# A change to a kernel

A Trainium2 kernel in raw Bass. Each change is traced through the code before it is run; then its result is given, and at the end why.

## The inputs

The reference program's inputs, by name, type and shape:

~~~text
x: float32 [1, 4096, 512]
ctx_1024: float32 [1, 3202, 512]
itok_BxS2_4_31999: int32 [1, 3202]
ctxb_2048x64: float32 [1, 3202, 64]
L0_xattn_A: float32 [64, 64]
L0_xattn_Bmat: float32 [512, 64]
L0_xattn_Cmat: float32 [64, 512]
L0_xattn_W_in: float32 [512, 512]
L0_xattn_b_in: float32 [512]
L0_xattn_W_qkv: float32 [1536, 512]
L0_xattn_b_qkv: float32 [1536]
L0_xattn_W_o: float32 [512, 512]
L0_xattn_b_o: float32 [512]
L0_xattn_W_prog: float32 [512, 64]
L0_xattn_b_prog: float32 [512]
L0_xattn_g1: float32 [512]
L0_xattn_beta1: float32 [512]
L0_xattn_g2: float32 [512]
L0_xattn_beta2: float32 [512]
~~~

## The kernel

This version passes the check below. Parts that the changes do not touch are left out, as marked.

~~~python
from contextlib import ExitStack
import concourse.bass as bass
from concourse import mybir
F32 = mybir.dt.float32
F32R = mybir.dt.float32r
I32 = mybir.dt.int32
ALU = mybir.AluOpType
ACT = mybir.ActivationFunctionType
AX_X = mybir.AxisListType.X
P = 128
T = 4096
KEYS = 3202
# ... lines 13 to 17 left out
HD = H // NH
SD = 64
EPS = 1e-5
SCALE = HD ** -0.5
GT = 2
GW = GT * P
X_G = T // GW
C_G = KPAD // GW
NG = X_G + C_G
# ... lines 27 to 29 left out
LN_SLOTS = 6
# ... lines 31 to 33 left out
BLOCKS = T // QB
# ... lines 35 to 41 left out
M_FIRST = NM + 2 * M_LEAD
def maxima_of(u, j):
    if u == 0:
        first, last = M_FIRST * j // NJ, M_FIRST * (j + 1) // NJ
    else:
        first = M_FIRST + 2 * (NJ * (u - 1) + j)
        last = first + 2
    return [(i // NM + 1, i % NM) for i in range(first, min(last, NM * (UNITS - 1)))]
def turn_step(u):
    return NJ - M_LEAD if u else NM * NJ // M_FIRST + 1
PAIR_ORDER = [2, 3, 0, 1]
K_PARTS = 4
A_TILES = [1, 5, 9, 13, 17, 21, 24]
B_TILES = [3, 7, 11, 15, 19]
P_TILES = [t for t in range(NT) if t not in A_TILES + B_TILES]
P_SUMS = len(P_TILES) + 1
PT_SLOTS = 6
def added(u, t):
    return u > 0 and t % 2 == 1
def tiles_added(u):
# ... lines 62 to 67 stand in the diff
    if value > 0:
        eng.wait_ge(sem, value)
def projected(n):
    return 4 * (n + 1) if n < X_G else 4 * X_G + 6 * (n + 1 - X_G)
def x_slot(n):
    return n % X_SLOTS if n < NG - 1 else (NG - 1 - 4) % X_SLOTS
def x_before(n):
    return n - X_SLOTS if n < NG - 1 else n - 4
def x_turn(n):
    return sum(x_slot(m) == x_slot(n) for m in range(n + 1))
def unit(w):
    return w % BLOCKS, PAIR_ORDER[w // BLOCKS]
def k_slot(w):
    return PAIRS - 2 + w // BLOCKS % 2
def p_sum(u, t):
    return P_SUMS * u + P_TILES.index(t) + 1
def a_sum(u, t):
    return 16 * ((len(A_TILES) + 1) * (u // 2) + A_TILES.index(t) + 1)
def b_sum(u, t):
    return 16 * (len(B_TILES) * u + B_TILES.index(t) + 1)
def build(nc, x, ctx, ctxb, w_qkv_t, w_o_t, w_in, bmat, w_prog_t, a_t, cmat, cols, bo_rows, b_prog, out):
    es = ExitStack()
    with es:
        base = -(-nc.sbuf_base // 32) * 32
        es.enter_context(nc.sbuf_tensor("arena", [P, 53200], F32))
        def at(name, shape, offset, dt=F32):
            return nc.alloc_sbuf_tensor_at(name, shape, dt, offset=base + 4 * offset)
        def sem(name):
            return es.enter_context(nc.semaphore(name))
# ... lines 97 to 100 left out
        o_scratch = nc.dram_tensor("o_scratch", [BLOCKS, 2, PAIRS, P, QB], F32).ap()
        VV = PAIRS * 2 * KPAD
        RR = VV + NT * H
# ... lines 104 to 113 left out
        n0 = at("n0", [P, 2, FC, GW], RR + 8192, F32R)
# ... lines 115 to 118 left out
        def q_stage(slot, lo):
            return kk[:, 1 + slot, lo, 0:FC * GW].rearrange("p (c k) -> p c k", c=FC)
# ... lines 121 to 149 left out
        ones = at("ones", [P, HD], RR + 12864)
        w_u = at("w_u", [P, FC, SD], RR + 12928)
        col = at("col", [P, 8, FC], RR + 13184)
        small = at("small", [P, 48], RR + 13216)
        stats = small[:, 0:12].rearrange("p (t s) -> p t s", t=GT)
        mv = small[:, 12:16].rearrange("p (t s) -> p t s", t=GT)
        ve = small[:, 16:18]
        yi = small[:, 18:20].bitcast(I32)
        ya = at("ya", [P, LN_SLOTS, GT], RR + 11776)
        yb = small[:, 24:26]
        nmr = at("nmr", [P, LN_SLOTS, GT], RR + 11792)
        cu = [small[0:SD, 30:31], small[SD:2 * SD, 30:31]]
        pad = small[:, 31:32]
        bqkv = small[:, 32:44].rearrange("p (w c) -> p w c", w=3)
        wo_raw = at("wo_raw", [P, FC, H], 10752)
        wo_hl = at("wo_hl", [P, 2, FC, H], 12800, F32R)
        og = at("og", [P, OG_SLOTS, 2, FC, GW], 6656, F32R)
        xb = at("xb", [P, 2, GT, H], 16896)
        bo = at("bo", [P, H], 18944)
# ... lines 169 to 175 stand in the diff
        s_all = at("s_all", [P, T], 6656)
        def x1(d):
            return x1_first[:, GT * d:GT * (d + 1)] if d < 10 else x1_last[:, GT * (d - 10):GT * (d - 9)]
        u_high = at("u_high", [P, T], RR)
        c1 = at("c1", [P, H], RR + 8192, F32R)
        c2 = at("c2", [P, H], RR + 8704, F32R)
        s1 = at("s1", [P, 2, GW], RR + 9216, F32R)
        s2 = at("s2", [P, 2, GW], RR + 9728, F32R)
        cb_sb = at("cb_sb", [P, NT, SD], RR + 4608)
        wp_sb = at("wp_sb", [SD, H], RR + 6272)
        bp = at("bp", [1, H], RR + 6784)
        cb_sum = at("cb_sum", [P, SD], RR + 7296)
        c_aug = at("c_aug", [SD + 1, H], RR + 7360)
        at_sb = at("at_sb", [P, SD], RR + 7872)
        mean = at("mean", [SD, 1], RR + 8000)
        flag_f = at("flag_f", [1, 2], RR + 8008)
        flag = at("flag", [1, 1], RR + 8016, I32)
# ... lines 193 to 203 stand in the diff
        ps = es.enter_context(nc.psum_tensor("ps", [P, 8, 512], F32))
        cols_loaded = sem("cols_loaded"); w_loaded = [sem("wq_loaded"), sem("wk_loaded"), sem("wv_loaded")]
        win_loaded = sem("win_loaded")
        consts = sem("consts"); ones_set = sem("ones_set")
        bias_mm = sem("bias_mm"); bias_ready = sem("bias_ready")
        wu_mm = sem("wu_mm"); wu_raw = sem("wu_raw"); cu_mm = sem("cu_mm"); wu_ready = sem("wu_ready")
        wq_hi = sem("wq_hi"); wq_lo = sem("wq_lo"); w_scaled = sem("w_scaled"); wkv_hi = sem("wkv_hi"); wkv_lo = sem("wkv_lo")
        xs_loaded = [sem(f"xs_loaded_{i}") for i in range(X_SLOTS)]
        ln_step = sem("ln_step"); ln_ready = sem("ln_ready"); normed = sem("normed"); turned = sem("turned")
        n_hi = sem("n_hi"); n_ready = sem("n_ready"); proj_done = sem("proj_done")
        q_hi = sem("q_hi"); q_ready = sem("q_ready"); q_stored = [sem("q_stored_0"), sem("q_stored_1")]
        k_stored = sem("k_stored"); k_loaded = sem("k_loaded")
        v_ready = sem("v_ready"); k_hi = sem("k_hi"); k_ready = sem("k_ready")
        qh_loaded = [sem(f"qh_loaded_{i}") for i in range(3)]; ql_loaded = [sem(f"ql_loaded_{i}") for i in range(2)]
        max_done = sem("max_done"); max_taken = sem("max_taken"); max_ready = sem("max_ready")
        max_turned = sem("max_turned"); shift_ready = sem("shift_ready")
        scored = sem("scored"); sh_stored = sem("sh_stored"); shb_loaded = sem("shb_loaded")
        shifted = sem("shifted"); exped = sem("exped"); pv_done = sem("pv_done")
        added_a = [sem("added_a_0"), sem("added_a_1")]; added_b = sem("added_b"); added_p = sem("added_p"); sum_spread = sem("sum_spread")
        den_taken = sem("den_taken"); den8_loaded = sem("den8_loaded"); rden_ready = sem("rden_ready")
        rden_stored = sem("rden_stored"); rdenb_loaded = sem("rdenb_loaded"); o_taken = sem("o_taken"); o_scaled = sem("o_scaled")
        o_hi = sem("o_hi"); o_lo = sem("o_lo"); o_stored = sem("o_stored")
        wo_loaded = sem("wo_loaded"); bo_loaded = sem("bo_loaded"); wo_hi = sem("wo_hi"); wo_lo = sem("wo_lo")
        bvb_ready = sem("bvb_ready"); bo_mm = sem("bo_mm"); bo_ready = sem("bo_ready")
        og_loaded = [sem(f"og_loaded_{i}") for i in range(OG_SLOTS)]; x2_loaded = [sem("x2_loaded_0"), sem("x2_loaded_1")]
        xb_ready = sem("xb_ready"); y_done = sem("y_done"); x1_ready = sem("x1_ready")
        ln2_ready = sem("ln2_ready"); normed2 = sem("normed2"); n2_turned = sem("n2_turned"); n2t_ready = sem("n2t_ready")
        u_done = sem("u_done"); u_ready = sem("u_ready")
        mod_loaded = sem("mod_loaded"); cb_summed = sem("cb_summed"); mean_mm = sem("mean_mm"); mean_ready = sem("mean_ready")
# ... lines 233 to 239 stand in the diff
        def halves(ap):
            return ap.rearrange("p (c k) -> p c k", c=2)
        def scan_halves():
            return ((h, slice(h * NCH // 2, (h + 1) * NCH // 2)) for h in (0, 1))
        @block.sync
        def _(sp):
            def load_xs(n):
                wait(sp, turned, 2 * (x_before(n) + 1))
                src = x.rearrange("(g t p) f -> g p t f", p=P, t=GT)[n] if n < X_G \
                    else ctx.rearrange("(g t p) f -> g p t f", p=P, t=GT)[n - X_G]
                sp.dma_start(xs(n)[:, :, :], src).then_inc(xs_loaded[x_slot(n)], 16)
            def store_q(n):
                sp.wait_ge(q_ready, FC * (n + 1))
                b, half = n // 2, n % 2
                for lo in (0, 1):
                    sp.dma_start(q_scratch[b, lo].rearrange("c p k -> p c k")[:, :, half * GW:(half + 1) * GW],
                                 q_stage(n % 2, lo).bitcast(F32)).then_inc(q_stored[n % 2], 16)
            def load_qh(w):
                b, p = unit(w)
# ... lines 259 to 262 left out
            def store_k(g):
                for p in (0, 1):
                    sp.wait_ge(k_ready, FC * g + (p + 1))
                    keys = slice(g * GW, (g + 1) * GW)
                    sp.dma_start(k_scratch[p][:, :, keys], kk[:, p, :, keys].bitcast(F32)).then_inc(k_stored, 16)
            def spread_shift(w):
# ... lines 269 to 271 left out
                wait(sp, shifted, tiles_added(w - 1))
# ... lines 273 to 278 left out
            def spread_rden(u):
# ... lines 280 to 282 left out
                wait(sp, o_scaled, u)
# ... lines 284 to 304 left out
            for n in range(X_SLOTS, NG):
                load_xs(n)
                if 0 <= n - X_SLOTS - 1 < X_G:
                    store_q(n - X_SLOTS - 1)
                if n == X_SLOTS + X_G + 1:
                    for half in (0, 1):
                        sp.wait_ge(q_stored[half], 32 * (X_G // 2))
                    load_qh(0)
                if n - X_SLOTS - 1 >= X_G:
                    store_k(n - X_SLOTS - 1 - X_G)
            for g in range(NG - X_SLOTS - 1 - X_G, C_G - 1):
# ... lines 316 to 325 left out
            def load_og(d):
                for lo in (0, 1):
                    src = o_scratch[d // 2, lo].rearrange("c p k -> p c k")[:, :, (d % 2) * GW:(d % 2 + 1) * GW]
                    sp.dma_start(og[:, d % OG_SLOTS, lo].bitcast(F32), src).then_inc(og_loaded[d % OG_SLOTS], 16)
# ... lines 330 to 333 left out
            for u in range(UNITS):
                wait(sp, scored, NT * u)
# ... lines 336 to 363 left out
            for d in range(2, X_G):
# ... lines 365 to 373 left out
                if d == 7:
# ... lines 375 to 378 left out
                    for half in (0, 1):
                        sp.dma_start(at_sb[half * SD:(half + 1) * SD, :], a_t).then_inc(mod_loaded, 16)
# ... lines 381 to 384 left out
            for d in range(X_G):
# ... lines 386 to 388 left out
            sp.wait_ge(stored, 16 * X_G)
        @block.gpsimd
        def _(pool):
# ... lines 392 to 395 left out
            nc.gpsimd.memset(ones[:, :], 1.0)
# ... lines 397 to 404 left out
            for w in (1, 2):
                pool.wait_ge(bias_mm, w + 1)
                for c in range(FC):
                    nc.gpsimd.tensor_scalar(w3[:, w, c], w3[:, w, c], g1[:, c:c + 1], None, ALU.mult)\
                        .then_inc(w_scaled, 1)
                for c in range(FC):
                    pool.wait_ge(wkv_hi, FC * (w - 1) + (c + 1))
                    nc.gpsimd.tensor_tensor(wkv[:, w - 1, 1, c], w3[:, w, c], wkv[:, w - 1, 0, c].bitcast(F32),
                                            ALU.subtract).then_inc(wkv_lo, 1)
# ... lines 414 to 417 left out
            def add_tile(u, t):
                n, acc = NT * u + t, accp[u % 2]
                pool.wait_ge(exped, n + 1)
                if t == 0:
                    wait(pool, added_a[u % 2], 16 * (len(A_TILES) + 1) * (u // 2))
                    nc.gpsimd.tensor_copy(acc[:, :], pt[n % PT_SLOTS][:, :]).then_inc(added_p, 1)
                else:
                    pool.wait_ge(added_p, p_sum(u, t) - 1)
                    nc.gpsimd.tensor_tensor(acc[:, :], acc[:, :], pt[n % PT_SLOTS][:, :], ALU.add).then_inc(added_p, 1)
            def send_a(u, t):
                n, acc = NT * u + t, acca[u % 2]
                pool.wait_ge(exped, n + 1)
                if t == A_TILES[0]:
                    wait(pool, sum_spread, u - 1)
                    nc.gpsimd.dma_start(acc[:, :], pt[n % PT_SLOTS][:, :]).then_inc(added_a[u % 2], 16)
                else:
                    pool.wait_ge(added_a[u % 2], a_sum(u, t) - 16)
                    nc.gpsimd.dma_start(acc[:, :], pt[n % PT_SLOTS][:, :], accum_op=ALU.add).then_inc(added_a[u % 2], 16)
            def send_b(u, t):
                n = NT * u + t
                pool.wait_ge(exped, n + 1)
                if t == B_TILES[0]:
                    wait(pool, added_p, P_SUMS * u)
                    nc.gpsimd.dma_start(accb[:, :], pt[n % PT_SLOTS][:, :]).then_inc(added_b, 16)
                else:
                    pool.wait_ge(added_b, b_sum(u, t) - 16)
                    nc.gpsimd.dma_start(accb[:, :], pt[n % PT_SLOTS][:, :], accum_op=ALU.add).then_inc(added_b, 16)
            def add_b(u):
# ... lines 446 to 448 left out
                nc.gpsimd.tensor_tensor(acc[:, :], acc[:, :], accb[:, :], ALU.add).then_inc(added_p, 1)
            def send_sum(u):
                pool.wait_ge(added_p, P_SUMS * (u + 1))
                pool.wait_ge(added_a[u % 2], a_sum(u, A_TILES[-1]))
                nc.gpsimd.dma_start(acca[u % 2][:, :], accp[u % 2][:, :], accum_op=ALU.add).then_inc(added_a[u % 2], 16)
            def scale_o(u):
                pool.wait_ge(rdenb_loaded, 32 * (u + 1))
                pool.wait_ge(o_taken, u + 1)
                nc.gpsimd.tensor_tensor(oraw[:, :], oraw[:, :], rdenb[:, :], ALU.mult).then_inc(o_scaled, 1)
            def low_o(u):
                pool.wait_ge(o_hi, u + 1)
                nc.gpsimd.tensor_tensor(ost[:, 1], oraw[:, :], ost[:, 0].bitcast(F32), ALU.subtract).then_inc(o_lo, 1)
            def add_bias(d):
                pool.wait_ge(x2_loaded[d % 2], 16 * (d // 2 + 1))
                for t in range(GT):
                    ins = nc.gpsimd.tensor_tensor(xb[:, d % 2, t], xb[:, d % 2, t], bo[:, :], ALU.add)
# ... lines 465 to 483 left out
            for d in range(2, X_G):
# ... lines 485 to 489 left out
            for d in range(X_G):
                pool.wait_ge(s_hi, d + 1)
                nc.gpsimd.tensor_tensor(s1[SD:2 * SD, d % 2], s_all[0:SD, d * GW:(d + 1) * GW],
                                        s1[0:SD, d % 2].bitcast(F32), ALU.subtract).then_inc(s_lo, 1)
        @block.scalar
        def _(act):
            def norm(n):
                act.wait_ge(ln_ready, n + 1)
                for t in range(GT):
                    ins = nc.scalar.activation(xs(n)[:, t], xs(n)[:, t], ACT.Identity,
                                               bias=nmr1[:, n // 2 % 2, n % 2 * GT + t:n % 2 * GT + t + 1],
                                               scale=ya1[:, n // 2 % 2, n % 2 * GT + t:n % 2 * GT + t + 1])
                ins.then_inc(normed, 1)
            def high_n(n):
                if n > 1:
                    act.wait_ge(proj_done, projected(n - 2))
                for k in (0, 1):
                    act.wait_ge(turned, 2 * n + (k + 1))
                    nc.scalar.activation(n_part(n % 2, 0)[:, 2 * k:2 * k + 2], halves(ps[:, k, :]), ACT.Copy)\
                        .then_inc(n_hi, 1)
            def high_q(n, chunks):
                wait(act, q_stored[n % 2], 32 * (n // 2))
                if n == 0:
                    act.wait_ge(bias_ready, 1)
                for c in chunks:
                    act.wait_ge(proj_done, projected(n - 1) + (c + 1))
                    nc.scalar.activation(q_stage(n % 2, 0)[:, c], ps[:, 2 + c, 0:GW], ACT.Identity,
                                         bias=bqkv[:, 0, c:c + 1]).then_inc(q_hi, 1)
            def take_v(g, t):
                act.wait_ge(proj_done, projected(X_G + g - 1) + (1, 4)[t])
                nc.scalar.activation(v[:, GT * g + t], ps[:, 7, :], ACT.Copy).then_inc(v_ready, 1)
            def high_k(g, c):
                act.wait_ge(proj_done, projected(X_G + g - 1) + (2, 3, 5, 6)[c])
                nc.scalar.activation(kk[:, c, 0, g * GW:(g + 1) * GW], ps[:, 2 + c % 3, 0:GW], ACT.Identity,
                                     bias=bqkv[:, 1, c:c + 1]).then_inc(k_hi, 1)
            act.wait_ge(cols_loaded, 16)
            act.wait_ge(w_loaded[0], 16)
            for c in range(FC):
                nc.scalar.activation(wq(0)[:, c], w3[:, 0, c], ACT.Identity, scale=g1[:, c:c + 1]).then_inc(wq_hi, 1)
# ... lines 529 to 531 left out
            for n in range(NG):
# ... lines 533 to 538 left out
                if n < X_G:
                    high_q(n, range(2 if n == 0 else 0, FC))
                    if 5 <= n < 13:
                        w, c = divmod(n - 5, FC)
                        act.wait_ge(w_scaled, n - 4)
                        nc.scalar.activation(wkv[:, w, 0, c], w3[:, w + 1, c], ACT.Copy).then_inc(wkv_hi, 1)
                else:
                    g = n - X_G
# ... lines 547 to 551 left out
                    if g == 0:
                        for half in (0, 1):
                            act.wait_ge(q_stored[half], 32 * (X_G // 2))
# ... lines 555 to 558 left out
            def shift(w):
# ... lines 560 to 562 left out
                nc.scalar.activation(sh[w % 2][0:HD + 1, :], ps[0:HD + 1, 7, :], ACT.Copy, scale=-1.0)\
                    .then_inc(shift_ready, 1)
            def exp_tile(u, t):
# ... lines 566 to 582 left out
                src = ps[:, b:b + 2, :].rearrange("p a k -> p (a k)")
                if t == NT - 1:
                    nc.scalar.activation(pt[n % PT_SLOTS][:, :], src, ACT.Exp, bias=pad[:, 0:1], scale=SCALE)\
                        .then_inc(exped, 1)
                else:
                    nc.scalar.activation(pt[n % PT_SLOTS][:, :], src, ACT.Exp, scale=SCALE).then_inc(exped, 1)
            def take_o(u):
                act.wait_ge(pv_done, NT * (u + 1))
                wait(act, o_lo, u)
                nc.scalar.activation(oraw[:, :], ps[:, 6, :], ACT.Copy).then_inc(o_taken, 1)
            def take_den(u):
                act.wait_ge(sum_spread, u + 1)
                wait(act, den8_loaded, 32 * u)
                nc.scalar.activation(den_sb[0:HD + 1, :], ps[0:HD + 1, 7, :], ACT.Copy).then_inc(den_taken, 1)
            def high_o(u):
                act.wait_ge(o_scaled, u + 1)
                wait(act, o_stored, 16 * u)
                nc.scalar.activation(ost[:, 0], oraw[:, :], ACT.Copy).then_inc(o_hi, 1)
            shift(0)
            for u in range(UNITS):
                for j in range(NJ):
# ... lines 604 to 611 left out
                    if j == turn_step(u) and u + 1 < UNITS:
                        shift(u + 1)
                    if u == UNITS - 2 and j in (3, 5, 7, 9):
                        c = (j - 3) // 2
                        act.wait_ge(wo_loaded, 16)
                        nc.scalar.activation(wo_hl[:, 0, c], wo_raw[:, c], ACT.Copy).then_inc(wo_hi, 1)
            take_o(UNITS - 1)
            def norm2(d):
                act.wait_ge(ln2_ready, d + 1)
                wait(act, n2_turned, 2 * d)
                for t in range(GT):
                    ins = nc.scalar.activation(xn[:, t], x1(d)[:, t], ACT.Identity,
                                               bias=nmr[:, d % LN_SLOTS, t:t + 1], scale=ya[:, d % LN_SLOTS, t:t + 1])
                ins.then_inc(normed2, 1)
            def take_n2(d):
                wait(act, u_done, d // 2)
                for k in (0, 1):
                    act.wait_ge(n2_turned, 2 * d + (k + 1))
                    nc.scalar.activation(nt[:, d % 2, 2 * k:2 * k + 2], halves(ps[:, 4 + k, :]), ACT.Copy)\
# ... lines 631 to 641 stand in the diff
                if d > 0 and d % 2 == 0:
                    take_u(d // 2 - 1)
                take_n2(d)
                if d == 0:
# ... lines 646 to 651 stand in the diff
                    for rows in (slice(0, SD), slice(SD, 2 * SD)):
# ... lines 653 to 678 stand in the diff
            def link(ins):
                steps[0] += 1
                ins.then_inc(ln_step, 1)
                dve.wait_ge(ln_step, steps[0])
            def inverse_root(mv_, ve_, yi_, yb_, y, mean_rows, out, done, count):
                link(nc.vector.tensor_scalar(ve_, mv_, EPS, None, ALU.add))
                link(nc.vector.tensor_scalar(yi_, ve_.bitcast(I32), 1, None, ALU.logical_shift_right))
                link(nc.vector.tensor_scalar(y.bitcast(I32), yi_, -1, 0x5F3759DF, ALU.mult, ALU.add))
                for _ in range(3):
                    link(nc.vector.tensor_tensor(yb_, y, y, ALU.mult))
                    link(nc.vector.scalar_tensor_tensor(out=yb_, in0=yb_, scalar=-0.5,
                                                        in1=ve_, op0=ALU.mult, op1=ALU.mult))
                    link(nc.vector.scalar_tensor_tensor(out=y, in0=yb_, scalar=1.5,
                                                        in1=y, op0=ALU.add, op1=ALU.mult))
                nc.vector.scalar_tensor_tensor(out=out, in0=mean_rows, scalar=-1.0, in1=y,
                                               op0=ALU.mult, op1=ALU.mult).then_inc(done, count)
            def norm_stats(n, last):
                a = n % 2 * GT
                dve.wait_ge(xs_loaded[x_slot(n)], 16 * x_turn(n))
# ... lines 698 to 701 left out
            def norm_scale(first, last):
                a, b = first % 2 * GT, last % 2 * GT + GT
                wait(dve, normed, first // 2 * 2 - 2)
# ... lines 705 to 710 left out
            def layernorm(slot, src, done):
                for t in range(GT):
                    ins = nc.vector.bn_stats(stats[:, t, :], src(t))
# ... lines 714 to 719 left out
            def low_n(n):
                for k in (0, 1):
                    dve.wait_ge(n_hi, 2 * n + (k + 1))
                    nc.vector.tensor_tensor(n_part(n % 2, 1)[:, 2 * k:2 * k + 2], halves(ps[:, k, :]),
                                            n_part(n % 2, 0)[:, 2 * k:2 * k + 2].bitcast(F32),
                                            ALU.subtract).then_inc(n_ready, 1)
            def low_q(n, chunks):
                for c in chunks:
                    dve.wait_ge(q_hi, FC * n + (c + 1))
                    nc.vector.scalar_tensor_tensor(out=q_stage(n % 2, 1)[:, c], in0=ps[:, 2 + c, 0:GW],
                                                   scalar=bqkv[:, 0, c:c + 1],
                                                   in1=q_stage(n % 2, 0)[:, c].bitcast(F32),
                                                   op0=ALU.add, op1=ALU.subtract).then_inc(q_ready, 1)
            def low_k(g):
                for c in range(FC):
                    dve.wait_ge(k_hi, FC * g + (c + 1))
                    nc.vector.scalar_tensor_tensor(out=kk[:, c, 1, g * GW:(g + 1) * GW], in0=ps[:, 2 + c % 3, 0:GW],
                                                   scalar=bqkv[:, 1, c:c + 1],
                                                   in1=kk[:, c, 0, g * GW:(g + 1) * GW].bitcast(F32),
                                                   op0=ALU.add, op1=ALU.subtract).then_inc(k_ready, 1)
            def take_max(w, m, i):
                if m == 0:
                    wait(dve, max_ready, w)
                dve.wait_ge(max_done, NM * w + (i + 1))
                src = ps[:, 5:7, :] if w == 0 else ps[:, 4:6, :]
                if m < NM - 2:
                    nc.vector.tensor_reduce(mx_part[:, m % QT, :, m // QT], src, AX_X, ALU.max).then_inc(max_taken, 1)
                else:
                    a = 2 * (m - (NM - 2))
                    nc.vector.tensor_reduce(mx_part[:, a:a + 2, :, 6].rearrange("p q h -> p h q"),
                                            src[:, :, 0:2 * TAIL_N].rearrange("p h (q k) -> p h q k", q=2),
                                            AX_X, ALU.max).then_inc(max_taken, 1)
            def row_max(w):
                dve.wait_ge(max_taken, NM * (w + 1))
                wait(dve, max_turned, w)
# ... lines 755 to 759 left out
            for c in range(FC):
                dve.wait_ge(wq_hi, c + 1)
                nc.vector.scalar_tensor_tensor(out=wq(1)[:, c], in0=w3[:, 0, c], scalar=g1[:, c:c + 1],
                                               in1=wq(0)[:, c].bitcast(F32), op0=ALU.mult, op1=ALU.subtract)\
# ... lines 764 to 766 left out
            nc.vector.tensor_tensor(bqkv[:, 0], ps[:, 7, 0:FC], bq, ALU.add).then_inc(bias_ready, 1)
# ... lines 768 to 770 left out
            for n in range(NG):
# ... lines 772 to 781 left out
                if n < X_G:
# ... lines 783 to 787 left out
                    if n == 4:
                        dve.wait_ge(cu_mm, 1)
                        for t in range(GT):
                            nc.vector.tensor_copy(cu[t], ps[0:SD, 6, 0:1])
                        nc.vector.tensor_tensor(w_u[:, :, :], w_u[:, :, :],
                                                g2.rearrange("p (c o) -> p c o", o=1).to_broadcast([P, FC, SD]),
                                                ALU.mult).then_inc(wu_ready, 1)
                    if n == 5:
                        dve.wait_ge(bias_mm, 3)
                        nc.vector.tensor_tensor(bqkv[:, 1:3], ps[:, 7, FC:3 * FC].rearrange("p (w c) -> p w c", w=2),
                                                col[:, 5:7, :], ALU.add).then_inc(bias_ready, 1)
                else:
                    g = n - X_G
# ... lines 801 to 808 left out
            def add_shift(u, t):
# ... lines 810 to 813 left out
                nc.vector.tensor_tensor(ps[:, b:b + 2, :], ps[:, b:b + 2, :], shb[u % 2][:, :, :], ALU.add)\
                    .then_inc(shifted, 1)
            def invert(u):
                dve.wait_ge(den8_loaded, 32 * (u + 1))
                wait(dve, rden_stored, 16 * u)
                nc.vector.reciprocal(rden8[:, :], den8[:, :]).then_inc(rden_ready, 1)
            def low_wo(c):
                dve.wait_ge(wo_hi, c + 1)
                nc.vector.tensor_tensor(wo_hl[:, 1, c], wo_raw[:, c], wo_hl[:, 0, c].bitcast(F32), ALU.subtract)\
                    .then_inc(wo_lo, 1)
            for u in range(UNITS):
                for j in range(NJ):
# ... lines 826 to 843 left out
                    if u == UNITS - 1 and j == 8:
                        dve.wait_ge(bo_mm, 1)
                        dve.wait_ge(bo_loaded, 16)
                        nc.vector.tensor_tensor(bo[:, :], ps[:, 4, :], bo[:, :], ALU.add).then_inc(bo_ready, 1)
            def add_x(d):
                dve.wait_ge(xb_ready, d + 1)
                for t in range(GT):
                    dve.wait_ge(y_done, GT * d + (t + 1))
                    nc.vector.tensor_tensor(x1(d)[:, t, :], ps[:, 2 + t, :], xb[:, d % 2, t], ALU.add)\
                        .then_inc(x1_ready, 1)
            def norm2_scale(d):
                dve.wait_ge(x1_ready, GT * (d + 1))
                wait(dve, normed2, d - LN_SLOTS + 1)
                layernorm(d % LN_SLOTS, lambda t: x1(d)[:, t, :], ln2_ready)
            add_x(0)
            for d in range(X_G):
                if d == 0:
                    add_x(1)
                if d > 1:
                    add_x(d)
                norm2_scale(d)
                if d == 7:
                    invert(UNITS - 1)
                if d == 11:
                    dve.wait_ge(o_scaled, UNITS)
                if d == 10:
                    dve.wait_ge(mod_loaded, 16 * 6)
                    nc.vector.memset(c2[SD:MOD_LO + 1].bitcast(F32), 0.0)
                    nc.vector.memset(s2[SD:MOD_LO + 1].bitcast(F32), 1.0).then_inc(c_cleared, 1)
                    nc.vector.tensor_reduce(cb_sum[:, :], cb_sb[:, :, :].rearrange("p t s -> p s t"), AX_X, ALU.add)\
                        .then_inc(cb_summed, 1)
                if d == 12:
# ... lines 876 to 881 stand in the diff
            dve.wait_ge(c_hi, 1)
# ... lines 883 to 904 stand in the diff
            nc.vector.tensor_scalar(flag[:, :], flag_f[:, 0:1], 0.0, None, ALU.is_le).then_inc(flag_ready, 1)
# ... lines 906 to 914 stand in the diff
                    nc.vector.tensor_tensor(x1(d)[:, t, :], ps[:, 4 + 2 * (d % 2) + t, :],
                                            x1(d)[:, t, :], ALU.add).then_inc(f_added, 1)
        @block.tensor
        def _(pe):
            mm = nc.tensor.matmul
            PASSES = [(k, a, b) for k in range(FC) for a, b in ((0, 0), (0, 1), (1, 0))]
            def turn(n):
                pe.wait_ge(normed, n + 1)
                wait(pe, n_ready, 2 * n)
                for c in range(FC):
                    for t in range(GT):
                        ins = nc.tensor.transpose(ps[:, c // 2, (c % 2) * GW + t * P:(c % 2) * GW + (t + 1) * P],
                                                  xs(n)[:, t, c * P:(c + 1) * P], ident[:, :])
                    if c % 2:
                        ins.then_inc(turned, 1)
            def bias(w, columns):
                pe.wait_ge(w_loaded[w], 16)
                for m in columns:
                    for k in range(FC):
                        ins = mm(ps[:, 7, FC * w + m:FC * w + m + 1], w3[:, w, k, m * P:(m + 1) * P], be1[:, k:k + 1],
# ... lines 935 to 937 left out
            def project_q(n, chunks):
                pe.wait_ge(n_ready, 2 * (n + 1))
                for c in chunks:
                    wait(pe, q_ready, FC * (n - 1) + (c + 1))
                    for i, (k, a, b) in enumerate(PASSES):
                        ins = mm(ps[:, 2 + c, 0:GW], wq(a)[:, k, c * P:(c + 1) * P], n_part(n % 2, b)[:, k],
                                 start=(i == 0), stop=(i == len(PASSES) - 1))
                    ins.then_inc(proj_done, 1)
            def project_v(n, t):
                g = n - X_G
                wait(pe, v_ready, GT * g + t)
                for i, (k, a, b) in enumerate(PASSES):
                    ins = mm(ps[:, 7, :], n_part(n % 2, a)[:, k, t * P:(t + 1) * P], wkv[:, 1, b, k],
                             start=(i == 0), stop=(i == len(PASSES) - 1))
                ins.then_inc(proj_done, 1)
            def project_k(n, c):
                g = n - X_G
                if g == 0 and c < 3:
                    pe.wait_ge(q_ready, FC * (X_G - 1) + (c + 1))
                wait(pe, k_ready, FC * g + 1 if c == 3 else FC * (g - 1) + (4, 2, 3)[c])
                for i, (k, a, b) in enumerate(PASSES):
                    ins = mm(ps[:, 2 + c % 3, 0:GW], wkv[:, 0, a, k, c * P:(c + 1) * P], n_part(n % 2, b)[:, k],
                             start=(i == 0), stop=(i == len(PASSES) - 1))
                ins.then_inc(proj_done, 1)
            def maxima(w, m, i):
                wait(pe, max_taken, NM * w + i)
# ... lines 964 to 968 left out
                for h in (0, 1):
                    r = slice(HD * h, HD * (h + 1))
                    bank = 5 + h if w == 0 else 4 + h
                    if m < NM - 2:
                        a = QB * (m // QT)
                        ins = mm(ps[:, bank, :], q[r, (m % QT) * P:(m % QT + 1) * P], kk[r, p, 0, a:a + QB],
                                 start=True, stop=True)
                    else:
                        for i in (0, 1):
                            qt = 2 * (m - (NM - 2)) + i
                            ins = mm(ps[:, bank, i * TAIL_N:(i + 1) * TAIL_N], q[r, qt * P:(qt + 1) * P],
                                     kk[r, p, 0, TAIL:KEYS], start=True, stop=True)
                ins.then_inc(max_done, 1)
            def turn_max(w):
                pe.wait_ge(max_ready, w + 1)
                wait(pe, den_taken, w - 1)
# ... lines 985 to 989 left out
            bias(0, range(3))
            turn(0)
            bias(0, range(3, FC))
            for n in range(NG):
                if 1 < n < NG - 1:
                    turn(n + 1)
                if n < X_G:
# ... lines 997 to 1004 left out
                    if n == 1:
                        pe.wait_ge(win_loaded, 32)
                        for m in range(FC):
                            for k in range(FC):
                                ins = mm(ps[:, 6, m * SD:(m + 1) * SD], win_sb[:, k, m * P:(m + 1) * P], b_sb[:, k, :],
                                         start=(k == 0), stop=(k == FC - 1))
                        ins.then_inc(wu_mm, 1)
                    if n == 2:
                        pe.wait_ge(bias_ready, 1)
                        bias(1, range(FC))
                        bias(2, range(FC))
                    if n == 3:
                        pe.wait_ge(wu_raw, 1)
                        for k in range(FC):
                            mm(ps[0:SD, 6, 0:1], b_sb[:, k, :], bin_[:, k:k + 1], start=(k == 0), stop=False)
                        for k in range(FC):
                            ins = mm(ps[0:SD, 6, 0:1], w_u[:, k, :], be2[:, k:k + 1], start=False, stop=(k == FC - 1))
                        ins.then_inc(cu_mm, 1)
                else:
                    g = n - X_G
# ... lines 1025 to 1032 left out
                    if g >= 2:
                        wait(pe, k_ready, FC * (2 * ((g - 2) // 2) + 1) + PAIR_ORDER[0] + 1)
# ... lines 1035 to 1049 left out
            def open_tile(u, t):
# ... lines 1051 to 1053 left out
                wait(pe, exped, NT * u + t - 1)
            def shift_scores(u, t, first):
                if t == 0:
                    pe.wait_ge(shift_ready, u + 1)
                for h, r in enumerate(rows):
                    ins = mm(ps[:, 2 * (t % 2) + h, :], ones_row[r, :], sh[u % 2][r, :], start=first, stop=not first)
                if not first:
                    ins.then_inc(scored, 1)
            def scores(u, t, first, last):
                p, b, key = k_slot(u), 2 * (t % 2), slice(t * P, (t + 1) * P)
                for h, r in enumerate(rows):
                    mm(ps[:, b + h, :], kk[r, p, 0, key], qh[u % 3][r, :], start=first, stop=False)
                for h, r in enumerate(rows):
                    mm(ps[:, b + h, :], kk[r, p, 1, key], qh[u % 3][r, :], start=False, stop=False)
                for h, r in enumerate(rows):
                    ins = mm(ps[:, b + h, :], kk[r, p, 0, key], ql[u % 2][r, :], start=False, stop=last)
# ... lines 1070 to 1079 left out
            def pv(u, t):
                n, p = NT * u + t, unit(u)[1]
                if t == 0:
                    wait(pe, o_taken, u)
                pe.wait_ge(exped, n + 1)
                for h in (0, 1):
                    f = P * p + HD * h
                    ins = mm(ps[HD * h:HD * (h + 1), 6, :], v[:, t, f:f + HD], pt[n % PT_SLOTS][:, h * QB:(h + 1) * QB],
                             start=(t == 0), stop=(t == NT - 1))
                ins.then_inc(pv_done, 1)
            def spread_sum(u):
# ... lines 1091 to 1093 left out
                for h in (0, 1):
                    ins = mm(ps[HD * h:HD * (h + 1), 7, :], ones[:, :], acca[u % 2][:, h * QB:(h + 1) * QB], start=True, stop=True)
                ins.then_inc(sum_spread, 1)
            def bias_o():
# ... lines 1098 to 1100 left out
                for k in range(FC):
                    ins = mm(ps[:, 4, :], bvb[:, k, :], wo_raw[:, k, :], start=(k == 0), stop=(k == FC - 1))
# ... lines 1103 to 1138 left out
            def project(d, t):
                pe.wait_ge(og_loaded[d % OG_SLOTS], 32 * (d // OG_SLOTS + 1))
                wait(pe, x1_ready, GT * (d - 1) + (t + 1))
                rows = slice(t * P, (t + 1) * P)
                for i, (k, a, b) in enumerate(PASSES):
                    ins = mm(ps[:, 2 + t, :], og[:, d % OG_SLOTS, a, k, rows], wo_hl[:, b, k],
                             start=(i == 0), stop=(i == len(PASSES) - 1))
                ins.then_inc(y_done, 1)
            def turn2(d):
                pe.wait_ge(normed2, d + 1)
                wait(pe, n2t_ready, 2 * d)
                for c in range(FC):
                    for t in range(GT):
                        ins = nc.tensor.transpose(ps[:, 4 + c // 2, (c % 2) * GW + t * P:(c % 2) * GW + (t + 1) * P],
                                                  xn[:, t, c * P:(c + 1) * P], ident[:, :])
                    if c % 2:
                        ins.then_inc(n2_turned, 1)
            def finish(i):
                pe.wait_ge(n2t_ready, 4 * (i + 1))
                wait(pe, u_ready, i)
                if i == 0:
                    pe.wait_ge(o_taken, UNITS)
                for k in range(FC):
                    for a in (0, 1):
                        ins = mm(ps[SD * a:SD * (a + 1), 6, 0:GW], w_u[:, k, :], nt[:, a, k],
# ... lines 1164 to 1168 left out
                project(d, 0)
                project(d, 1)
            for d in range(X_G):
                if d + AHEAD < X_G:
                    project(d + AHEAD, 0)
                if d > 0 and d % 2 == 0:
                    finish(d // 2 - 1)
                if d + AHEAD < X_G:
                    project(d + AHEAD, 1)
                turn2(d)
                if d == 0:
                    spread_sum(UNITS - 1)
                if d == 6:
                    pe.wait_ge(cb_summed, 1)
                    pe.wait_ge(den_taken, UNITS)
                    mm(ps[0:SD, 7, 0:1], cb_sum[:, :], ones[:, 0:1], start=True, stop=True).then_inc(mean_mm, 1)
                if d == 8:
                    pe.wait_ge(mean_ready, 1)
                    mm(ps[0:1, 7, :], mean[:, :], wp_sb[:, :], start=True, stop=True).then_inc(mod_mm, 1)
# ... lines 1188 to 1210 stand in the diff
                for t in range(GT):
                    wait(pe, f_added, GT * (d - 2) + (t + 1))
                    b = 4 + 2 * (d % 2) + t
                    mm(ps[:, b, :], s1[:, d % 2, t * P:(t + 1) * P], c1[:, :], start=True, stop=False)
                    mm(ps[:, b, :], s2[0:MOD_LO + 1, d % 2, t * P:(t + 1) * P], c2[0:MOD_LO + 1, :], start=False, stop=True)\
                        .then_inc(f_done, 1)
def kernel(**inputs):
    import numpy as np
    import concourse.bacc as bacc
    from concourse.bass_utils import run_bass_kernel_spmd
    g = {k.replace("L0_xattn_", ""): np.asarray(a) for k, a in inputs.items()}
    def column(a):
        return a.reshape(FC, P).T
    def padded(a):
        return np.concatenate([a, np.zeros((KPAD - KEYS, a.shape[1]), a.dtype)], axis=0)
    b_q, b_k, b_v = g["b_qkv"].reshape(3, H)
    arrays = {
        "x": g["x"].reshape(T, H),
        "ctx": padded(g["ctx_1024"].reshape(KEYS, H)),
# ... lines 1230 to 1234 left out
        "w_prog_t": g["W_prog"].T,
        "a_t": g["A"].T,
# ... lines 1237 to 1246 left out
    out = nc.dram_tensor("out", [T, H], F32, kind="ExternalOutput").ap()
    build(nc, *args, out)
    r = run_bass_kernel_spmd(nc, [arrays], core_ids=[0])
    return r.results[0]["out"].reshape(1, T, H)
~~~

## The check

Each version is built for the chip and then run in the instruction-level simulator with its race detector on. The run must end, and the outputs must be finite and agree with the reference within bounds. A version can fail by a data race, a semaphore race, a deadlock, NaN or inf, wrong values, a read of memory that it has not written, or a refusal by the build. The simulator fills memory that was never written with NaN and refuses most reads of bytes that still belong to an earlier tile.

## Change 1, to the kernel above

~~~diff
--- before.py
+++ after.py
@@ -62,6 +62,9 @@
     return NJ * max(u - 1, 0)
 LCH = 16
 NCH = T // LCH
+WARM = 12
+SCAN_FROM = LCH - WARM
+SCAN_TO = 2 * LCH - 1
 TOL2 = 2.0 ** -38
 MOD_LO = 96
 def wait(eng, sem, value):
@@ -169,7 +172,8 @@
         bvb = at("bvb", [P, FC, P], 19456)
         x1_first = at("x1_first", [P, 10 * GT, H], 19968)
         x1_last = at("x1_last", [P, 6 * GT, H], 0)
-        su = at("su", [P, T + LCH], 30208)
+        su = at("su", [P, T], 30208)
+        su_seq = at("su_seq", [P, T], 10752)
         nt = at("nt", [P, 2, FC, GW], 34320)
         xn = at("xn", [P, GT, H], 36368)
         work = at("work", [P, 1024], 37392)
@@ -193,11 +197,13 @@
         u_low, v_all = su[0:SD, 0:T], su[SD:2 * SD, 0:T]
         end1 = work[SD:2 * SD, 0:NCH]
         diff = work[SD:2 * SD, NCH:2 * NCH]
-        ends2 = work[0:SD, 512:512 + NCH]
-        excess = work[0:SD, 768:768 + NCH]
-        uv_steps = su[:, 0:T].rearrange("p (c k) -> p k c", k=LCH)
-        v_steps = v_all.rearrange("p (c k) -> p k c", k=LCH)
-        v_next = su[SD:2 * SD, LCH:T + LCH].rearrange("p (c k) -> p k c", k=LCH)
+        ends = work[0:SD, 512:512 + NCH]
+        bound = work[0:SD, 768:768 + NCH]
+        excess = xn[0:SD, 0, 0:NCH]
+        u_tokens = u_low.rearrange("p (k c) -> p c k", c=NCH)
+        uv_steps = su[:, :].rearrange("p (k c) -> p k c", c=NCH)
+        v_steps = v_all.rearrange("p (k c) -> p k c", c=NCH)
+        v_seq = su_seq[SD:2 * SD, :]
         u_steps = u_high[SD:2 * SD, :].rearrange("p (c k) -> p k c", k=LCH)
         s_steps = s_all[0:SD, :].rearrange("p (c k) -> p k c", k=LCH)
         g1, be1, g2, be2, bq, bk, bv_, bin_ = (col[:, i, :] for i in range(8))
@@ -233,7 +239,7 @@
         mod_mm = sem("mod_mm"); mod_ready = sem("mod_ready")
         c_cleared = sem("c_cleared"); c_hi = sem("c_hi"); c_ready = sem("c_ready")
         z_done = sem("z_done"); silu_done = sem("silu_done"); st_ready = sem("st_ready")
-        cmp_step = sem("cmp_step"); sums_done = sem("sums_done"); flag_ready = sem("flag_ready"); tick = sem("tick")
+        v_cleared = sem("v_cleared"); v_started = sem("v_started"); seq_set = sem("seq_set"); seq_hi = sem("seq_hi"); seq_lo = sem("seq_lo"); cmp_step = sem("cmp_step"); sums_done = sem("sums_done"); flag_ready = sem("flag_ready"); tick = sem("tick")
         seq_z = sem("seq_z"); seq_silu = sem("seq_silu"); seq_st = sem("seq_st")
         s_hi = sem("s_hi"); s_lo = sem("s_lo"); f_done = sem("f_done"); f_added = sem("f_added"); stored = sem("stored")
         block = es.enter_context(nc.Block())
@@ -631,11 +637,12 @@
                         .then_inc(n2t_ready, 1)
             def take_u(i):
                 act.wait_ge(u_done, i + 1)
-                for out_ in (u_low, u_high[SD:2 * SD]):
-                    for a in (0, 1):
-                        col0 = (2 * i + a) * GW
-                        ins = nc.scalar.activation(out_[:, col0:col0 + GW], ps[SD * a:SD * (a + 1), 6, 0:GW], ACT.Identity,
-                                                   bias=cu[a])
+                for a in (0, 1):
+                    d = 2 * i + a
+                    src = ps[SD * a:SD * (a + 1), 6, 0:GW]
+                    nc.scalar.activation(u_tokens[:, d * GW // LCH:(d + 1) * GW // LCH, :],
+                                         src.rearrange("p (c k) -> p c k", k=LCH), ACT.Identity, bias=cu[a])
+                    ins = nc.scalar.activation(u_high[SD:2 * SD, d * GW:(d + 1) * GW], src, ACT.Identity, bias=cu[a])
                 ins.then_inc(u_ready, 1)
             for d in range(X_G):
                 norm2(d)
@@ -646,6 +653,9 @@
                     take_den(UNITS - 1)
                 if d == 5:
                     high_o(UNITS - 1)
+                if d == 12:
+                    act.wait_ge(v_cleared, 1)
+                    nc.scalar.activation(v_steps[:, SCAN_FROM, :], v_steps[:, 0, :], ACT.Silu).then_inc(v_started, 1)
                 if d == 13:
                     act.wait_ge(mod_ready, 1)
                     act.wait_ge(c_cleared, 1)
@@ -653,26 +663,38 @@
                         nc.scalar.activation(c1[rows, :], c_aug[0:SD, :], ACT.Copy)
                     nc.scalar.activation(c2[SD:SD + 1, :], c_aug[SD:SD + 1, :], ACT.Copy).then_inc(c_hi, 1)
             take_u(X_G // 2 - 1)
-            for k in range(2 * LCH - 1):
-                if k == 2 * LCH - 2:
+            for k in range(SCAN_FROM, SCAN_TO):
+                if k == SCAN_TO - 1:
                     act.wait_ge(cmp_step, 1)
                 for h, c in scan_halves():
-                    act.wait_ge(z_done, 2 * k + (h + 1))
-                    out_ = v_next[:, 0, c] if k == LCH - 1 else v_steps[:, (k + 1) % LCH, c]
-                    nc.scalar.activation(out_, ps[0:SD, h, 0:NCH // 2], ACT.Silu).then_inc(silu_done, 1)
+                    act.wait_ge(z_done, 2 * (k - SCAN_FROM) + (h + 1))
+                    z = ps[0:SD, h, 0:NCH // 2]
+                    if k == LCH - 1:
+                        n = min(c.stop + 1, NCH) - (c.start + 1)
+                        nc.scalar.activation(v_steps[:, 0, c.start + 1:c.start + 1 + n], z[:, 0:n], ACT.Silu).then_inc(silu_done, 1)
+                    else:
+                        nc.scalar.activation(v_steps[:, (k + 1) % LCH, c], z, ACT.Silu).then_inc(silu_done, 1)
+            def high_s(d):
+                src = s_all[0:SD, d * GW:(d + 1) * GW]
+                nc.scalar.activation(s1[0:SD, d % 2], src, ACT.Copy)
+                return nc.scalar.activation(s2[0:SD, d % 2], src, ACT.Copy)
+            act.wait_ge(st_ready, LCH)
+            for d in (0, 1):
+                high_s(d).then_inc(s_hi, 1)
             act.wait_ge(flag_ready, 1)
             good = act.value_load(flag[0:1, 0:1], min_val=0, max_val=1)
             with act.If(good == 0):
+                nc.scalar.activation(su_seq[0:SD, :], u_high[SD:2 * SD, :], ACT.Copy).then_inc(seq_set, 1)
                 with act.Fori(0, T - 1) as n:
                     act.wait_ge(seq_z, n + 1)
-                    nc.scalar.activation(v_all[:, bass.ds(n + 1, 1)], ps[0:SD, 0, 0:1], ACT.Silu).then_inc(seq_silu, 1)
+                    nc.scalar.activation(v_seq[:, bass.ds(n + 1, 1)], ps[0:SD, 0, 0:1], ACT.Silu).then_inc(seq_silu, 1)
                 act.wait_ge(seq_st, 1)
-            act.wait_ge(st_ready, 1 + LCH)
-            for d in range(X_G):
-                wait(act, f_done, GT * (d - 1))
-                src = s_all[0:SD, d * GW:(d + 1) * GW]
-                nc.scalar.activation(s1[0:SD, d % 2], src, ACT.Copy)
-                nc.scalar.activation(s2[0:SD, d % 2], src, ACT.Copy).then_inc(s_hi, 1)
+                act.wait_ge(s_lo, 2)
+                for d in (0, 1):
+                    high_s(d).then_inc(seq_hi, 1)
+            for d in range(2, X_G):
+                act.wait_ge(f_done, GT * (d - 1))
+                high_s(d).then_inc(s_hi, 1)
         @block.vector
         def _(dve):
             steps = [0]
@@ -876,6 +898,8 @@
                     dve.wait_ge(mean_mm, 1)
                     nc.vector.tensor_scalar(mean[:, :], ps[0:SD, 7, 0:1], 1.0 / KEYS, None, ALU.mult)\
                         .then_inc(mean_ready, 1)
+                if d == 12:
+                    nc.vector.memset(v_steps[:, 0, :], 0.0).then_inc(v_cleared, 1)
                 if d == 14:
                     dve.wait_ge(mod_mm, 1)
                     nc.vector.tensor_tensor(c_aug[SD:SD + 1, :], ps[0:1, 7, :], bp[:, :], ALU.add).then_inc(mod_ready, 1)
@@ -883,22 +907,19 @@
             nc.vector.tensor_tensor(c2[0:SD], c_aug[0:SD, :], c1[0:SD].bitcast(F32), ALU.subtract)
             nc.vector.tensor_tensor(c2[MOD_LO:MOD_LO + 1], c_aug[SD:SD + 1, :], c2[SD:SD + 1].bitcast(F32),
                                     ALU.subtract).then_inc(c_ready, 1)
-            dve.wait_ge(u_ready, X_G // 2)
-            nc.vector.memset(v_steps[:, 0, :], 0.0).then_inc(st_ready, 1)
-            dve.wait_ge(silu_done, 2 * (LCH - 1))
+            dve.wait_ge(silu_done, 2 * (WARM - 1))
             nc.vector.tensor_copy(end1, v_steps[:, LCH - 1, :]).then_inc(cmp_step, 1)
+            nc.vector.tensor_tensor(ends, v_steps[:, LCH - 1, :], u_steps[:, LCH - 1, :], ALU.add).then_inc(cmp_step, 1)
+            dve.wait_ge(cmp_step, 2)
+            nc.vector.scalar_tensor_tensor(out=bound, in0=ends, scalar=-TOL2, in1=ends,
+                                           op0=ALU.mult, op1=ALU.mult).then_inc(cmp_step, 1)
             for k in range(LCH):
-                dve.wait_ge(silu_done, 2 * (LCH + k))
+                dve.wait_ge(silu_done, 2 * (WARM + k))
+                if k == LCH - 1:
+                    nc.vector.tensor_tensor(diff, v_steps[:, k, :], end1, ALU.subtract).then_inc(cmp_step, 1)
                 nc.vector.tensor_tensor(s_steps[:, k, :], v_steps[:, k, :], u_steps[:, k, :], ALU.add).then_inc(st_ready, 1)
-            nc.vector.tensor_tensor(diff, v_steps[:, LCH - 1, :], end1, ALU.subtract).then_inc(cmp_step, 1)
-            dve.wait_ge(st_ready, 1 + LCH)
-            ends = s_steps[:, LCH - 1, :]
-            nc.vector.tensor_tensor(ends2, ends, ends, ALU.mult).then_inc(cmp_step, 1)
-            dve.wait_ge(cmp_step, 3)
+            dve.wait_ge(cmp_step, 4)
             nc.vector.tensor_tensor(excess, diff, diff, ALU.mult).then_inc(cmp_step, 1)
-            dve.wait_ge(cmp_step, 4)
-            nc.vector.scalar_tensor_tensor(out=excess, in0=ends2, scalar=-TOL2, in1=excess,
-                                           op0=ALU.mult, op1=ALU.add).then_inc(cmp_step, 1)
             dve.wait_ge(sums_done, 1)
             nc.vector.tensor_reduce(flag_f[:, 0:1], ps[0:1, 2, 0:NCH], AX_X, ALU.max).then_inc(cmp_step, 1)
             dve.wait_ge(cmp_step, 6)
@@ -906,9 +927,15 @@
             dve.wait_ge(flag_ready, 1)
             good = dve.value_load(flag[0:1, 0:1], min_val=0, max_val=1)
             with dve.If(good == 0):
+                nc.vector.memset(v_seq[:, 0:1], 0.0).then_inc(seq_set, 1)
                 dve.wait_ge(seq_silu, T - 1)
-                nc.vector.tensor_tensor(s_all[0:SD, :], v_all, u_high[SD:2 * SD, :], ALU.add).then_inc(seq_st, 1)
+                dve.wait_ge(s_lo, 2)
+                nc.vector.tensor_tensor(s_all[0:SD, :], v_seq, u_high[SD:2 * SD, :], ALU.add).then_inc(seq_st, 1)
                 dve.wait_ge(seq_st, 1)
+                for d in (0, 1):
+                    dve.wait_ge(seq_hi, d + 1)
+                    nc.vector.tensor_tensor(s1[SD:2 * SD, d], s_all[0:SD, d * GW:(d + 1) * GW],
+                                            s1[0:SD, d].bitcast(F32), ALU.subtract).then_inc(seq_lo, 1)
             for d in range(X_G):
                 for t in range(GT):
                     dve.wait_ge(f_done, GT * d + (t + 1))
@@ -1188,23 +1215,28 @@
             finish(X_G // 2 - 1)
             pe.wait_ge(mod_loaded, 16 * 6)
             pe.wait_ge(u_ready, X_G // 2)
-            pe.wait_ge(st_ready, 1)
-            for k in range(2 * LCH - 1):
+            pe.wait_ge(v_started, 1)
+            for k in range(SCAN_FROM, SCAN_TO):
                 for h, c in scan_halves():
-                    wait(pe, silu_done, 2 * (k - 1) + (h + 1))
+                    wait(pe, silu_done, 2 * (k - 1 - SCAN_FROM) + (h + 1))
                     mm(ps[0:SD, h, 0:NCH // 2], at_sb[:, :], uv_steps[:, k % LCH, c], start=True, stop=True)\
                         .then_inc(z_done, 1)
+            pe.wait_ge(cmp_step, 3)
+            mm(ps[0:1, 2, 0:NCH], ones[0:SD, 0:1], bound, start=True, stop=False)
             pe.wait_ge(cmp_step, 5)
-            mm(ps[0:1, 2, 0:NCH], ones[0:SD, 0:1], excess, start=True, stop=True).then_inc(sums_done, 1)
+            pe.wait_ge(cmp_step, 3)
+            mm(ps[0:1, 2, 0:NCH], ones[0:SD, 0:1], excess, start=False, stop=True).then_inc(sums_done, 1)
             pe.wait_ge(flag_ready, 1)
             good = pe.value_load(flag[0:1, 0:1], min_val=0, max_val=1)
             with pe.If(good == 0):
-                mm(ps[0:SD, 0, 0:1], at_sb[:, :], su[:, 0:1], start=True, stop=True).then_inc(seq_z, 1)
+                pe.wait_ge(seq_set, 2)
+                mm(ps[0:SD, 0, 0:1], at_sb[:, :], su_seq[:, 0:1], start=True, stop=True).then_inc(seq_z, 1)
                 with pe.Fori(1, T - 1) as n:
                     pe.wait_ge(seq_silu, n)
                     pe.sem_inc(tick, 1)
-                    mm(ps[0:SD, 0, 0:1], at_sb[:, :], su[:, bass.ds(n, 1)], start=True, stop=True)\
+                    mm(ps[0:SD, 0, 0:1], at_sb[:, :], su_seq[:, bass.ds(n, 1)], start=True, stop=True)\
                         .then_inc(seq_z, 1)
+                pe.wait_ge(seq_lo, 2)
             pe.wait_ge(c_ready, 1)
             for d in range(X_G):
                 pe.wait_ge(s_lo, d + 1)
~~~

### Trace

1. The hunks, in order.
 - Constants: WARM = 12, SCAN_FROM = 4, SCAN_TO = 31.
 - `su` shrinks to [P, T] at 30208; new `su_seq` [P, T] at 10752.
 - Views: `su` becomes step-major (k c); `ends`, `bound` in `work`; `excess` moves to `xn`.
 - Semaphores: `v_cleared`, `v_started`, `seq_set`, `seq_hi`, `seq_lo` are added.
 - ScalarE: `take_u` scatters into `u_tokens`; a Silu seeds row 4 at d == 12; the scan is 27 steps; `high_s(0)` and `high_s(1)` run before the flag; the fallback uses `su_seq`.
 - VectorE: a memset of row 0 at d == 12; `ends` and `bound` computed early; `diff` before the last sum; fallback low parts.
 - TensorE: 27 steps, the bound sum split into two matmuls in bank 2, and the fallback on `su_seq`.

2. Space. `su` is 30208 to 34304, below `nt` at 34320. `su_seq` is 10752 to 14848, over `wo_raw` (10752 to 12800) and part of `wo_hl`. The last reader of `wo_hl` is `project(15, 1)`, whose `y_done` VectorE meets in `add_x(15)`, before it raises `flag_ready`. Both `su_seq` writers come after `flag_ready`. `s_all` ends at 6656 + 4096 = 10752, so they do not overlap.

3. Layout. NCH = 4096/16 = 256. `u_tokens` has element (c, k) at k*256 + c. For d = 0 the target is chunks 0 to 15 by 16 steps, for d = 15 chunks 240 to 255. The source "p (c k)" has the same 16 by 16 shape. Token c*16 + k therefore lands in row k, column c, the position `uv_steps` reads. `u_high` stays token-major and `u_steps` reads it so.

4. Is row 4 ready before the first matmul? VectorE runs `memset(v_steps[:, 0, :], 0.0).then_inc(v_cleared, 1)` at d == 12, after `norm2_scale(12)`. ScalarE's `norm2(12)` needs `ln2_ready` 13, raised before that memset, so its wait on `v_cleared` has no cycle with it. `v` occupied this area (26624 to 39936, if KPAD is 3328). VectorE has by then met `normed2` 7, and ScalarE raises that after `take_o(UNITS - 1)`, which waited for all `pv_done`. Silu of 0 is 0 in row 4. TensorE waits for `v_started` and `u_ready` 8. Closed.

5. Scan counts. k = 4: TensorE's wait values are -1 and 0, skipped; ScalarE waits `z_done` 1 and 2. k = 5: TensorE waits `silu_done` 1 and 2. k = 30: TensorE waits 2*25 + 1 = 51 and 52, ScalarE 53 and 54. The total is 54 = 2*27, equal to VectorE's last `2 * (WARM + k)` at k = 15. Banks 0 and 1 alternate with matching waits.

6. Wrap at k = 15. Half 0 has n = min(129, 256) - 1 = 128 and writes columns 1 to 128. Half 1 has n = 256 - 129 = 127 and writes 129 to 255. Could half 1 at k = 16 read column 128 too soon? It waits for `silu_done` 2*11 + 2 = 24, which covers both halves. Half 0 needs columns 0 to 127, covered by 23 and the memset. Column 0 of row 0 stays 0, the true start state.

7. Row 15. It is written first at k = 14, which brings `silu_done` to 22 = 2*(WARM - 1), where VectorE begins:
 `nc.vector.tensor_copy(end1, v_steps[:, LCH - 1, :]).then_inc(cmp_step, 1)` and then `nc.vector.tensor_tensor(ends, v_steps[:, LCH - 1, :], u_steps[:, LCH - 1, :], ALU.add).then_inc(cmp_step, 1)`.
 Both read row 15. It is written again at k = 30, since (30 + 1) % 16 = 15. ScalarE's guard there is `act.wait_ge(cmp_step, 1)`. The value 1 is reached when the copy completes; the new addition makes it 2. Does another path order the addition before the write? At k = 30 ScalarE also waits for `z_done` 53 and 54; TensorE's matmuls wait only for `silu_done`, which ScalarE raises itself. Between k = 14 and k = 30 neither engine waits for anything from VectorE. VectorE's own `dve.wait_ge(cmp_step, 2)` orders only VectorE.
 So the read of row 15 by `ends` (partitions 64 to 127, columns 0 to 255) and the Silu write at k = 30 are unordered. The intervening scan makes an overlap in time unlikely, but time is not an order: the Trainium skill (the architecture overview) says that engines run in parallel and synchronize only through semaphores.

8. Remaining `cmp_step` uses. The order is end1 1, ends 2, bound 3, diff 4, excess 5, reduce 6. TensorE waits for 3, then 5; its second `pe.wait_ge(cmp_step, 3)` is already met. `bound` opens bank 2 with start, `excess` adds to it, and no other matmul comes between. `diff` reads row 15 after `silu_done` 54, and `end1` is complete by VectorE's wait for 2. `excess` in `xn` follows `turn2(15)` through `z_done` and `silu_done`.

9. Operands. `ends` has both inputs at partition 64 and its output at 0; `excess` has both inputs from `diff`. Input quadrants agree, which meets the Trainium skill's VectorE rule on two SBUF inputs. The `ones[0:SD, 0:1]` and `bound` operands both begin at partition 0.

10. Outputs. `st_ready` now counts 16, and ScalarE waits for 16 before `high_s(0)`. GpSimd consumes `s_hi` 1 and 2 and raises `s_lo`. From d = 2 ScalarE waits for `f_done` 2, which frees slot 0. In the fallback, VectorE and ScalarE wait for `s_lo` 2 before overwriting `s_all` and `s1`, and TensorE waits for `seq_lo` 2. `seq_set` 2 needs both its increments. The counts close.

11. Does the shorter warm-up change the values? It starts at row 4 and runs 12 steps, and a mismatch beyond the bound selects the sequential branch, which writes the whole state. How fast the recurrence contracts cannot be settled from the printed data, but either branch gives a valid result.

12. Weighing. The scan arithmetic, wrap and fallback close. One fault stands: the added read for `ends` is not covered by `act.wait_ge(cmp_step, 1)`, and the write at k = 30 reuses the row. It is a missing order on every schedule, though the values would usually survive it. The forecast is a data race on row 15 of `v_steps`, between VectorE's `ends` read and ScalarE's last scan step; the doubt is whether the detector sees it with the accesses so far apart in time.

Verdict before the run: it fails with a data race (chance of passing: 36 in 100).

### Result

The version failed with a data race.

~~~text
RaceCondition: Single-core race (core 0)
WRITE(su_109) without proper synchronization with prior op READ(su_109) which is DVE instruction #2114, but this WRITE is only synchronized with DVE instructions through #2113.
Prior Instruction I-12901 : DVE TensorTensor out=[dt.float32@work_113_set+512:[[1024, 64], [1, 256]]] in=[dt.float32@su_109_set+265984:[[4096, 64], [1, 256]], dt.float32@u_high_115_set+262159:[[4096, 64], [16, 256]]] op=AluOpType.add  update:S[cmp_step]++1
Current Instruction I-8530 : ACT Activation wait:S[z_done]>=53 out=[dt.float32@su_109_set+265984:[[4096, 64], [1, 128]]] in=[dt.float32@ps_set:[[4096, 64], [1, 128]], 0, 1, 0] func=ActivationFunctionType.Silu  update:S[silu_done]++1
~~~

## Trying a fix

Step 7 found this. DVE #2114 is the `ends` addition; #2113, as far as the write is ordered, is the `end1` copy. I-8530, waiting for `z_done` 53, is ScalarE's half 0 at k = 30. Its guard must count both `cmp_step` increments.

~~~diff
--- before.py
+++ after.py
@@ -666,5 +666,5 @@
             for k in range(SCAN_FROM, SCAN_TO):
                 if k == SCAN_TO - 1:
-                    act.wait_ge(cmp_step, 1)
+                    act.wait_ge(cmp_step, 2)
                 for h, c in scan_halves():
                     act.wait_ge(z_done, 2 * (k - SCAN_FROM) + (h + 1))
~~~

At 2, `cmp_step` has counted the copy and the addition, so both halves of the last Silu follow both reads of row 15. VectorE reaches 2 from `silu_done` 22 alone, so no wait cycle arises. `bound` and `diff` come later on the same engine. The remaining risk is a fault the stop concealed: the early `high_s` calls, the split sum in bank 2, or a sequential branch taken after the shorter warm-up. The printed counts for these close. Chance of passing: 88 in 100.

The patched version passed the check.

The pass confirms that the wait for 2 orders both reads of row 15 before the last scan write; the patched version was not run on a chip. The patch cures the fault and gives up nothing but the freedom to overwrite before the addition ends. "From `silu_done` 22 alone" is not exact: VectorE first passes `dve.wait_ge(c_hi, 1)`, but ScalarE raises `c_hi` before its scan. Whether the sequential branch ran is not shown.

## Why change 1 failed

In the kernel before the change, the `end1` copy was VectorE's one read of row 15 before the rewrite, and the old `ends` came from `s_steps`, so a wait for 1 was enough. The rule comes from the Trainium skill's overview, that engines synchronize only through semaphores, and the run bears it out.

On a chip (not run) the order is equally missing, but sixteen scan steps separate the accesses and a late read would alter only `ends` and `bound`, and through them the flag, so visible harm is not settled.

The trace in hindsight. The forecast was right, by the right cause. Step 7 decided it: it set the new count against the old wait and looked for another path between the engines before concluding. Step 4 used an assumed KPAD, marked as such. The result settles the doubt in step 12 over distance in time: the detector judged order, not time. The patched version keeps every other hunk, so its pass is consistent with the layout, wrap, count and operand steps; whether the sequential branch ran is not shown, so the fallback parts of steps 10 and 11 are not proven by it.

To carry over. When a change adds a read of a buffer that is later rewritten, recount the semaphore value at which the overwriting engine is released, because a threshold that covered the old readers need not cover the new one.
